# A change to a kernel

A Trainium2 kernel in raw Bass. Each change is traced through the code before it is run; then its result is given, and at the end why.

## The inputs

From the reference program:

~~~python
kernel_name = 'mk_conv_seq_d2_conv_nchw96_r4_8a7427'
~~~

The reference program's inputs, by name, type and shape:

~~~text
x: float32 [32, 24, 56, 56]
L0_conv_conv_w: float32 [24, 1, 7, 7]
L0_conv_conv_b: float32 [24]
L0_conv_ln_g: float32 [24]
L0_conv_ln_b: float32 [24]
L0_conv_w1: float32 [24, 96]
L0_conv_b1: float32 [96]
L0_conv_w2: float32 [96, 24]
L0_conv_b2: float32 [24]
L0_conv_layer_scale: float32 [24, 1, 1]
L1_conv_fc1_w: float32 [24, 24]
L1_conv_fc1_b: float32 [24]
L1_conv_fc1_s: float32 [24]
L1_conv_fc1_t: float32 [24]
L1_conv_ew: float32 [48, 48]
L1_conv_eb: float32 [48]
L1_conv_es: float32 [48]
L1_conv_et: float32 [48]
L1_conv_fc2_w: float32 [24, 48]
L1_conv_fc2_b: float32 [24]
L1_conv_fc2_s: float32 [24]
L1_conv_fc2_t: float32 [24]
~~~

## The kernel

This version passes the check below. Parts that the changes do not touch are left out, as marked.

~~~python
import concourse.bass as bass
import concourse.mybir as mybir
from contextlib import ExitStack
B, C, HW = 32, 24, 56
F = 4 * C
O = 2 * C
KS = 7
PAD = KS // 2
WS = 8
NN = WS * WS
NB = 8
NBP = 3
IMG = HW * HW
CHAN = C * IMG
G = 4
Q = B // (2 * G)
SR = WS
L = SR * HW
NS = HW // SR
NI = Q * NS
NSTEP = 2 * NI
WX = HW // WS
NBLK = 4
LB = L // NBLK
NU = NI * WX
W2 = HW // 2
NSH = (KS + 1) // 2
NCB = 4
ICH = B // 2
KC = 64 + HW
ZL = 2 * HW - 1
NEG = -16384.0
TAKEN = 2.0 ** 100
COLS = {}
# ... lines 35 to 44 left out
NCOL = _at
def build(nc, x, zfilt, params, out):
    F32, BF = mybir.dt.float32, mybir.dt.bfloat16
    ALU, ACT = mybir.AluOpType, mybir.ActivationFunctionType
    ctx = ExitStack()
    with ctx:
        def sb(name, shape, dt=F32):
            return ctx.enter_context(nc.sbuf_tensor(name, shape, dt))
        def sem(name):
            return ctx.enter_context(nc.semaphore(name))
        def at_least(eng, s, count):
            if isinstance(count, int) and count <= 0:
                return
            eng.wait_ge(s, count)
        conv_d = nc.dram_tensor("conv_d", (C, 2, HW, B, W2), F32, kind="Internal").ap()
        x1_d = nc.dram_tensor("x1_d", (NI, G, 2 * C, L), F32, kind="Internal").ap()
        par = sb("par", [128, NCOL])
        def P(name):
            a, n = COLS[name]
            return par[:, a:a + n]
        toep = [sb(f"toep{i}", [KC, NSH, KC]) for i in range(NCB)]
        xrow = [sb(f"xrow{i}", [KC, B, HW + 2 * PAD]) for i in range(NCB)]
        NBUF = 4
        ht = sb("ht", [128, NBUF, L])
# ... lines 69 to 84 left out
        wp = sb("wp", [128, G * O])
        wq = sb("wq", [128, G, 2, 2 * O])
        gb = sb("gb", [128, 1])
        f2 = sb("f2", [128, 64])
        c2 = sb("c2", [128, 1])
        identb = sb("identb", [128, 128], BF)
        nidentb = sb("nidentb", [128, 128], BF)
        unmark = sb("unmark", [128, 128], BF)
        prefb = sb("prefb", [128, 128], BF)
        negb = sb("negb", [128, G, NN], BF)
        i2b = sb("i2b", [128, NN], BF)
        x1t = ht[:, :, :].rearrange("p (b u) l -> p b u l", b=2)
        x1r = xt[:, :, :].rearrange("p (b u) l -> p b u l", b=2)
        outs = x1o[:, :, :].rearrange("p (b u) l -> p b u l", b=2)
        yb = sb("yb", [128, 2, WX, 2, NN])
        xa = sb("xa", [128, 2, WX, 2, NN])
        rnt = sb("rnt", [128, WX, 2, NN])
        xb = sb("xb", [128, 2, WX, 2, NN])
        xam = sb("xam", [128, 2, WX, 2, G, NN])
        sq2 = sb("sq2", [128, 2 * L])
        nv = sb("nv", [128, WX * G])
        rn = sb("rn", [128, WX * G])
        rne = sb("rne", [128, WX, G, 32])
        t8 = sb("t8", [128, 2 * G, NB])
        marked = sb("marked", [128, 2, G, NN], BF)
        mts = sb("mts", [128, G * NN], BF)
        slot = sb("slot", [128, 2, G, NN], BF)
        onehot = sb("onehot", [128, 2, G, NB, NN], BF)
        pb = sb("pb", [128, 2, 3, G, 2 * O], BF)
        red = sb("red", [2 * O, 2, 2, G, NN])
        red9 = sb("red9", [2 * O, 2, G, NN])
        qs = sb("qs", [2 * O, 2, G, NN])
        hq = sb("hq", [2 * O, 2, G, NN])
        gg = sb("gg", [2 * O, 2, G, NN])
        og = sb("og", [2 * O, 2, G, SR, WX, WS])
        bank = ctx.enter_context(nc.psum_tensor("bank", [128, 8, 512], F32))
        par_in, zeroed, mhalf_set, ready, lnb_dot, wq_set = sem("par_in"), sem("zeroed"), sem("mhalf_set"), sem("ready"), sem("lnb_dot"), sem("wq_set")
        conv_in = [sem(f"conv_in{i}") for i in range(NCB)]
        conv_dup = sem("conv_dup")
        conv_mm = sem("conv_mm")
        conv_evac_a, conv_evac_v = sem("conv_evac_a"), sem("conv_evac_v")
        conv_out = [sem(f"conv_out{i}") for i in range(NCB)]
        h_in = [sem(f"h_in{i}") for i in range(NBUF)]
        x_in = [sem(f"x_in{i}") for i in range(NBUF)]
        x1_out = [sem(f"x1_out{i}") for i in range(NBUF)]
        ctr_d, var_d, mm1_d, mm2_d = sem("ctr_d"), sem("var_d"), sem("mm1_d"), sem("mm2_d")
        sq_d, gelu_d, ve_d, pow_d, hn_d, x1_dn = (sem("sq_d"), sem("gelu_d"), sem("ve_d"), sem("pow_d"), sem("hn_d"),
                                                  sem("x1_dn"))
        hcs_d, rse_d, rb_d = sem("hcs_d"), sem("rse_d"), sem("rb_d")
        s = {}
        for name in ("fc1_mm", "y_done", "ysq_done", "norm_mm", "nv_done", "rn_done", "rne_done", "rn_mm", "rnt_done", "xa_done", "xasq_done",
                     "half_mm", "xb_done", "xam_done", "dist_mm", "p_mm", "hi_done", "res1_mm", "mid_done", "res2_mm", "lo_done", "t8_done",
                     "mark_done", "mt_mm", "mts_done", "slot_mm", "slot_done", "onehot_done", "onehot_pool", "gat_mm",
                     "red_done", "self_mm", "node_done", "q_done", "addq_done",
                     "geg_done", "og_done", "fc2_mm", "fc2_out", "fin_done"):
            s[name] = sem("g_" + name)
        x1t_in = [sem(f"x1t_in{i}") for i in range(2)]
        x1r_in = [sem(f"x1r_in{i}") for i in range(2)]
        final_out = [sem(f"final_out{i}") for i in range(2)]
        CL = ICH * W2
        block = ctx.enter_context(nc.Block())
        @block.sync
        def _(sp):
            sp.dma_start(par[:, :], params).then_inc(par_in, 16)
            sp.wait_ge(zeroed, 1)
            def load_channel(c, b):
                sp.dma_start(xrow[b][0:HW, :, PAD:PAD + HW], x[:, c, :, :].rearrange("b h w -> h b w")
                             ).then_inc(conv_in[b], 16)
                for pi, po, s0, kx0 in ((0, 0, 0, 0), (1, 1, 0, 0), (1, 0, 0, 1), (0, 1, 1, 1)):
                    src = zfilt[c, kx0:KS, 0:HW]
                    n = (KS - kx0 + 1) // 2
                    band = bass.AP(tensor=src.tensor, offset=src.offset, ap=[[1, HW], [2 * ZL, n], [1, HW]])
                    sp.dma_start(toep[b][64 * pi:64 * pi + HW, s0:s0 + n, 64 * po:64 * po + HW], band
                                 ).then_inc(conv_in[b], 16)
            def store_channel(c, b):
                sp.wait_ge(conv_evac_a, c + 1)
                sp.wait_ge(conv_evac_v, c + 1)
                for p in range(2):
                    sp.dma_start(conv_d[c, p, :, :, :].rearrange("h b v -> h (b v)"), cvo[b][64 * p:64 * p + HW, :]
                                 ).then_inc(conv_out[b], 16)
            for b in range(NCB):
                load_channel(b, b)
            with sp.Fori(0, C // NCB - 1) as j:
                for b in range(NCB):
                    sp.wait_ge(conv_mm, NCB * j + (b + 1))
                    load_channel(NCB * j + (NCB + b), b)
                    store_channel(NCB * j + b, b)
            for b in range(NCB):
                store_channel(C - NCB + b, b)
            for b in range(NCB):
                sp.wait_ge(conv_out[b], 32 * (C // NCB))
            sp.wait_ge(zeroed, 2)
            def load_h(m, r):
                i, u = m // 2, r % 2
                q, st = i // NS, i % NS
                at_least(sp, ctr_d, m - NBUF + 1)
                for g in range(G):
                    sp.dma_start(ht[32 * g:32 * g + C, r, :].rearrange("c (p h v) -> c p h v", p=2, v=W2),
                                 conv_d[:, :, bass.ds((NS - 1) * SR - SR * st, SR), 8 * q + 2 * g + u, :]
                                 ).then_inc(h_in[r], 16)
            def load_x(m, r):
                i, u = m // 2, r % 2
                q, st = i // NS, i % NS
                at_least(sp, x1_dn, m - NBUF + 1)
                for g in range(G):
                    sp.dma_start(xt[32 * g:32 * g + C, r, :],
                                 x[8 * q + 2 * g + u, :, bass.ts(st, SR), :].rearrange("c h w -> c (h w)")
                                 ).then_inc(x_in[r], 16)
            def store_step(m, r):
                i, u = m // 2, r % 2
                sp.wait_ge(x1_dn, m + 1)
                for g in range(G):
                    sp.dma_start(x1_d[i, g, u * C:(u + 1) * C, :], x1o[32 * g:32 * g + C, r, :]).then_inc(x1_out[r], 16)
            for r in range(NBUF):
                load_h(r, r)
            for r in range(NBUF):
                load_x(r, r)
            for r in range(NBUF):
                load_h(NBUF + r, r)
            with sp.Fori(0, NSTEP // NBUF - 2) as j:
                for r in range(NBUF):
                    store_step(NBUF * j + r, r)
                    load_x(NBUF * j + (NBUF + r), r)
                    load_h(NBUF * j + (2 * NBUF + r), r)
            for r in range(NBUF):
                store_step(NSTEP - 2 * NBUF + r, r)
                load_x(NSTEP - NBUF + r, r)
            def load_iter(i, b):
                at_least(sp, s["fc1_mm"], 2 * (i - 1))
                for g in range(G):
                    sp.dma_start(x1t[32 * g:32 * g + C, b, :, :],
                                 x1_d[i, g, :, :].rearrange("(u c) l -> c u l", u=2)).then_inc(x1t_in[b], 16)
            def load_res(i, b):
                at_least(sp, s["fin_done"], 2 * (i - 1))
                for h in range(2):
                    sp.dma_start(x1r[64 * h:64 * h + 2 * C, b, :, :],
                                 x1_d[i, h:G:2, :, :].rearrange("g p l -> p g l")).then_inc(x1r_in[b], 16)
            def store_iter(i, b):
                q, st = i // NS, i % NS
                sp.wait_ge(s["fin_done"], 2 * (i + 1))
                for h in range(2):
                    for gp in range(2):
                        dst = out[bass.ds(8 * q + 4 * gp + 2 * h, 2), :, bass.ts(st, SR), :]
                        sp.dma_start(dst.rearrange("b c h w -> (b c) (h w)"), outs[64 * h:64 * h + 2 * C, b, gp, :]
                                     ).then_inc(final_out[b], 16)
            for r in range(NBUF):
                sp.wait_ge(x1_out[r], 16 * G * (NSTEP // NBUF - 1))
            sp.wait_ge(ctr_d, NSTEP)
            for b in range(2):
                load_iter(b, b)
            for r in range(NBUF):
                store_step(NSTEP - NBUF + r, r)
            for b in range(2):
                load_res(b, b)
            load_iter(2, 0)
            for r in range(NBUF):
                sp.wait_ge(x1_out[r], 16 * G * (NSTEP // NBUF))
            with sp.Fori(0, NI // 2 - 2) as j:
                for b in range(2):
                    load_iter(2 * j + (b + 3), 1 - b)
                    store_iter(2 * j + b, b)
                    load_res(2 * j + (b + 2), b)
            load_iter(NI - 1, 1)
            for b in range(2):
                store_iter(NI - 4 + b, b)
                load_res(NI - 2 + b, b)
            for b in range(2):
                store_iter(NI - 2 + b, b)
            for b in range(2):
                sp.wait_ge(final_out[b], 64 * (NI // 2))
        @block.gpsimd
        def _(pool):
            for b in range(NCB):
                nc.gpsimd.memset(toep[b][:, :, :], 0.0)
                last = nc.gpsimd.memset(xrow[b][:, :, :], 0.0)
            last.then_inc(zeroed, 1)
            nc.gpsimd.memset(mhalf[:, :], -0.5).then_inc(mhalf_set, 1)
            nc.gpsimd.memset(rse[:, :, :, :, :], 0.0)
            nc.gpsimd.memset(rne[:, :, :, :], 1.0)
            for t in (ht, xt):
                last = nc.gpsimd.memset(t[:, :, :], 0.0)
            last.then_inc(zeroed, 1)
            nc.gpsimd.memset(xam[:, :, :, :, :, :], 0.0)
            nc.gpsimd.memset(pb[:, :, :, :, :], 0.0).then_inc(zeroed, 1)
            pool.wait_ge(mhalf_set, 1)
            def inv_std(m):
                pool.wait_ge(ve_d, m + 1)
                at_least(pool, rse_d, m)
                nc.gpsimd.tensor_tensor(rs[:, :], ve[:, :], mhalf[0:LB, 0:NBLK * G], ALU.pow).then_inc(pow_d, 1)
            inv_std(0)
            with pool.Fori(1, NSTEP) as m:
                inv_std(m)
            def inv_norm(i):
                pool.wait_ge(s["nv_done"], i + 1)
                at_least(pool, s["rne_done"], i)
                nc.gpsimd.tensor_tensor(rn[:, :], nv[:, :], mhalf[:, :], ALU.pow).then_inc(s["rn_done"], 1)
            def add_q(n, k):
                pool.wait_ge(s["q_done"], n + 1)
                pool.wait_ge(s["node_done"], n + 1)
                at_least(pool, s["geg_done"], n)
                nc.gpsimd.tensor_tensor(hq[:, :, :, :].rearrange("p h g i -> p h (g i)"),
                                        red9[:, :, :, :].rearrange("p h g i -> p h (g i)"),
                                        qs[:, k, :, :].rearrange("p g i -> p (g i)").unsqueeze(1).broadcast_to(
                                            [2 * O, 2, G * NN]), ALU.add).then_inc(s["addq_done"], 1)
            def some_onehot(n, k):
                for t in range(NB - NBP, NB):
                    last = nc.gpsimd.tensor_scalar(onehot[:, k, :, t, :], slot[:, k, :, :], float(t + 1 - 99), None,
                                                   ALU.is_equal)
                last.then_inc(s["onehot_pool"], 1)
            def scale_y(i, b, k):
                lo, hi = ((0, 4), (4, WX))[k]
                pool.wait_ge(s["rnt_done"], 2 * i + (k + 1))
                nc.gpsimd.tensor_tensor(xa[:, b, lo:hi, :, :].rearrange("p w u i -> p (w u i)"),
                                        rnt[:, lo:hi, :, :].rearrange("p w u i -> p (w u i)"),
                                        yb[:, b, lo:hi, :, :].rearrange("p w u i -> p (w u i)"), ALU.mult
                                        ).then_inc(s["xa_done"], 1)
            def add_x(i, b, old, gp):
                if gp == 0:
                    pool.wait_ge(x1r_in[b], 32 * (old + 1))
                pool.wait_ge(s["fc2_out"], 2 * i + (gp + 1))
                nc.gpsimd.tensor_tensor(outs[:, b, gp, :], outs[:, b, gp, :], x1r[:, b, gp, :], ALU.add
                                        ).then_inc(s["fin_done"], 1)
            def pool_slot(n, i, j, r, add=True, ahead1=True, pre=True, post=True):
# ... lines 308 to 323 left out
            for k in range(2):
                scale_y(0, 0, k)
            pool_slot(-1, -1, -1, 2 * WX - 1, add=False, pre=False, post=False)
            for n in range(3 * WX):
                pool_slot(n, n // WX, (n - WX) // (2 * WX), n % (2 * WX), add=n > 0, post=n >= WX)
            with pool.Fori(1, NI // 2 - 1) as j:
                for r in range(WX, 3 * WX):
                    pool_slot(2 * WX * j + r, 2 * j + r // WX, j, r % (2 * WX))
            for n in range(NU - WX, NU):
                pool_slot(n, NI - 1, NI // 2 - 1, n % (2 * WX), ahead1=n + 1 < NU, pre=False)
            add_q(NU - 1, 1)
            for gp in range(2):
                add_x(NI - 1, 1, NI // 2 - 1, gp)
        @block.scalar
        def _(act):
            act.wait_ge(par_in, 16)
            def conv_leave(j, b):
                act.wait_ge(conv_mm, NCB * j + (b + 1))
                at_least(act, conv_out[b], 32 * j)
                nc.scalar.activation(cvo[b][:, 0:CL], bank[0:KC, 2 * b, 0:CL], ACT.Identity,
                                     bias=P("conv_b")[0:KC, bass.ds(NCB * j + b, 1)], scale=1.0
                                     ).then_inc(conv_evac_a, 1)
            for b in range(NCB):
                conv_leave(0, b)
            with act.Fori(1, C // NCB) as j:
                for b in range(NCB):
                    conv_leave(j, b)
            def square(m, r):
                act.wait_ge(ctr_d, m + 1)
                nc.scalar.activation(sq[:, :], bank[:, 0, 0:L], ACT.Square).then_inc(sq_d, 1)
                at_least(act, hn_d, m - NBUF + 1)
                nc.scalar.copy(hcs[:, r % NBUF, :], bank[:, 0, 0:L]).then_inc(hcs_d, 1)
            def gelu(m, r):
                for t in range(3):
                    act.wait_ge(mm1_d, 3 * m + (t + 1))
                    nc.scalar.activation(gl[:, t, :], bank[:, 3 + t, 0:L], ACT.Gelu, bias=b1s[:, t:t + 1], scale=1.0
                                         ).then_inc(gelu_d, 1)
            act.wait_ge(ready, 1)
            act.wait_ge(zeroed, 3)
            for m in range(3):
                square(m, m)
            for m in range(NBUF):
                square(m + 3, m + 3)
                gelu(m, m)
            with act.Fori(1, NSTEP // NBUF - 1) as j:
                for r in range(NBUF):
                    square(NBUF * j + (r + 3), r + 3)
                    gelu(NBUF * j + r, r)
            for m in range(NSTEP - NBUF, NSTEP):
                if m + 3 < NSTEP:
                    square(m + 3, m + 3)
                gelu(m, m)
            def make_y(i, b):
                for u in range(2):
                    act.wait_ge(s["fc1_mm"], 2 * i + (u + 1))
                    nc.scalar.activation(yb[:, b, :, u, :], bank[:, 6 + u, 0:L].rearrange("p (w i) -> p w i", w=WX), ACT.Identity, bias=c1[:, 0:1],
                                         scale=P("s1")).then_inc(s["y_done"], 1)
            def square_y(i, b):
                act.wait_ge(s["y_done"], 2 * (i + 1))
                nc.scalar.activation(sq2[:, :], yb[:, b, :, :, :].rearrange("p w u i -> p (w u i)"), ACT.Square).then_inc(s["ysq_done"], 1)
            def square_xa(i, b):
                act.wait_ge(s["xa_done"], 2 * (i + 1))
                nc.scalar.activation(sq2[:, :], xa[:, b, :, :, :].rearrange("p w u i -> p (w u i)"), ACT.Square).then_inc(s["xasq_done"], 1)
            def take_norm(i, k):
                lo, hi = ((0, 4), (4, WX))[k]
                act.wait_ge(s["rn_mm"], 2 * i + (k + 1))
                nc.scalar.copy(rnt[:, lo:hi, :, :].rearrange("p w u i -> p (w u i)"),
                               bank[:, 6 + k, 0:(hi - lo) * 2 * NN]).then_inc(s["rnt_done"], 1)
            def take_xb(i, b, u):
                act.wait_ge(s["half_mm"], 2 * i + (u + 1))
                nc.scalar.copy(xb[:, b, :, :, :].rearrange("p w u i -> p (w u i)")[:, u * L:(u + 1) * L],
                               bank[:, 6 + u, 0:L]).then_inc(s["xb_done"], 1)
            def spread_xa(i, b, g):
                at_least(act, s["dist_mm"], WX * (i - 1))
                nc.scalar.copy(xam[32 * g:32 * g + 32, b, :, :, g, :].rearrange("p w u i -> p (w u) i"),
                               xa[32 * g:32 * g + 32, b, :, :, :].rearrange("p w u i -> p (w u) i")
                               ).then_inc(s["xam_done"], 1)
            def fc2_leave(i, b, old, gp):
                act.wait_ge(s["fc2_mm"], 2 * (2 * i + (gp + 1)))
                if gp == 0:
                    at_least(act, final_out[b], 64 * old)
                nc.scalar.activation(outs[:, b, gp, :], bank[:, 6 + gp, 0:L], ACT.Identity, bias=c2[:, 0:1], scale=1.0
                                     ).then_inc(s["fc2_out"], 1)
            def split(n, k, part, waits, done):
                act.wait_ge(waits, n + 1)
                src = bank[:, 3, 0:G * O].rearrange("p (g o) -> p g o", g=G)
                for u in range(2):
                    last = nc.scalar.copy(pb[64 * u:64 * u + 64, k, part, :, u * O:(u + 1) * O],
                                          src[64 * u:64 * u + 64, :, :])
                last.then_inc(done, 1)
            def act_slot(n, i, j, r, gather=True, add=True, ahead1=True, ahead2=True, pre=True, post=True, early=True):
# ... lines 415 to 423 left out
                if ahead2:
                    act.wait_ge(s["mt_mm"], n + 3)
                    nc.scalar.copy(mts[:, :], bank[:, 4, 0:G * NN]).then_inc(s["mts_done"], 1)
                if ahead1:
# ... lines 428 to 432 left out
                if add:
                    act.wait_ge(s["addq_done"], n)
                    at_least(act, s["og_done"], n - 1)
                    nc.scalar.activation(gg[:, :, :, :], hq[:, :, :, :], ACT.Gelu, bias=gb[0:2 * O, 0:1], scale=1.0
                                         ).then_inc(s["geg_done"], 1)
                if gather:
                    act.wait_ge(s["self_mm"], n + 1)
                    at_least(act, s["addq_done"], n - 1)
                    nc.scalar.copy(qs[:, r % 2, :, :].rearrange("p g i -> p (g i)"), bank[0:2 * O, 5, G * NN:2 * G * NN]
                                   ).then_inc(s["q_done"], 1)
                if ahead2:
                    act.wait_ge(s["slot_mm"], n + 3)
                    at_least(act, s["onehot_done"], n + 1)
                    if NBP:
                        at_least(act, s["onehot_pool"], n + 1)
                    nc.scalar.copy(slot[:, r % 2, :, :].rearrange("p g i -> p (g i)"), bank[:, 4, G * NN:2 * G * NN]
                                   ).then_inc(s["slot_done"], 1)
                if pre and wx in (2, 3):
                    for g in (2 * wx - 4, 2 * wx - 3):
                        spread_xa(i + 1, (b + 1) % 2, g)
                if pre and wx == 1:
                    take_norm(i + 1, 0)
                if pre and wx == 3:
                    take_xb(i + 1, (b + 1) % 2, 1)
                if post and wx in (4, 5):
                    fc2_leave(i - 1, (b + 1) % 2, j, wx - 4)
                if early and wx == 6:
                    make_y(i + 2, b)
            make_y(0, 0)
            square_y(0, 0)
            for k in range(2):
                take_norm(0, k)
            square_xa(0, 0)
            for u in range(2):
                take_xb(0, 0, u)
            for g in range(G):
                spread_xa(0, 0, g)
            act_slot(-2, -1, -1, 12, gather=False, add=False, ahead1=False, pre=False, post=False)
            act_slot(-1, -1, -1, 13, gather=False, add=False, pre=False, post=False)
            for n in range(3 * WX):
                act_slot(n, n // WX, (n - WX) // (2 * WX), n % (2 * WX), add=n > 0, post=n >= WX)
            with act.Fori(1, NI // 2 - 2) as j:
                for r in range(WX, 3 * WX):
                    act_slot(2 * WX * j + r, 2 * j + r // WX, j, r % (2 * WX))
            for n in range(NU - 3 * WX, NU):
                i = n // WX
                act_slot(n, i, (i - 1) // 2, n % (2 * WX), ahead1=n + 1 < NU, ahead2=n + 2 < NU, pre=i + 1 < NI,
                         early=i + 2 < NI)
            act_slot(NU, NI, 0, 0, gather=False, ahead1=False, ahead2=False, pre=False, post=False)
            for gp in range(2):
                fc2_leave(NI - 1, 1, NI // 2 - 1, gp)
        @block.vector
        def _(dve):
            dve.wait_ge(par_in, 16)
            def duplicate(j, b):
                dve.wait_ge(conv_in[b], 80 * (j + 1))
                nc.vector.tensor_copy(xrow[b][64:64 + HW, :, 0:HW + 2 * PAD - 1], xrow[b][0:HW, :, 1:HW + 2 * PAD]
                                      ).then_inc(conv_dup, 1)
            def conv_leave(j, b):
                dve.wait_ge(conv_mm, NCB * j + (b + 1))
                at_least(dve, conv_out[b], 32 * j)
                nc.vector.tensor_scalar(cvo[b][:, CL:2 * CL], bank[0:KC, 2 * b + 1, 0:CL],
                                        P("conv_b")[0:KC, bass.ds(NCB * j + b, 1)], None, ALU.add
                                        ).then_inc(conv_evac_v, 1)
            for b in range(NCB):
                duplicate(0, b)
            conv_leave(0, 0)
            with dve.Fori(1, C // NCB) as j:
                for b in range(NCB):
                    duplicate(j, b)
                    if b < NCB - 1:
                        conv_leave(j - 1, b + 1)
                    else:
                        conv_leave(j, 0)
            for b in range(1, NCB):
                conv_leave(C // NCB - 1, b)
            dve.wait_ge(lnb_dot, 1)
            nc.vector.tensor_tensor(b1s[:, :], bank[:, 6, 0:3], P("b1"), ALU.add)
            nc.vector.tensor_scalar(w1g[:, :, :].rearrange("p t m -> p (t m)"), P("w1"), P("ln_g"), None, ALU.mult)
            for t in range(3):
                nc.vector.tensor_tensor(w2s[:, t, :], P("w2")[:, 128 * t:128 * t + 128], P("ls_row"), ALU.mult)
            nc.vector.tensor_tensor(b2s[:, :], P("b2"), P("ls"), ALU.mult)
            nc.vector.scalar_tensor_tensor(c1[:, :], P("b1f"), P("s1"), P("t1"), ALU.mult, ALU.add)
            nc.vector.tensor_tensor(wp[:, :].rearrange("p (g o) -> p g o", g=G), P("wb").rearrange("p (g o) -> p g o", g=G),
                                    P("es_row").unsqueeze(1).broadcast_to([128, G, O]), ALU.mult)
            wqf = wq[:, :, :, :].rearrange("p g u m -> p (g u m)")
            nc.vector.tensor_tensor(wqf, P("wa_q"), P("wb_q"), ALU.subtract).then_inc(wq_set, 1)
            dve.wait_ge(wq_set, 1)
            wqv = wq[:, :, :, :].rearrange("p g u (v o) -> p (g u v) o", v=2)
            nc.vector.tensor_tensor(wqv, wqv, P("es_row").unsqueeze(1).broadcast_to([128, 4 * G, O]), ALU.mult)
            nc.vector.scalar_tensor_tensor(gb[:, :], P("eb"), P("es"), P("et"), ALU.mult, ALU.add)
            nc.vector.tensor_tensor(f2[:, :], P("fc2"), P("s2_row"), ALU.mult)
            nc.vector.scalar_tensor_tensor(c2[:, :], P("b2f"), P("s2"), P("t2"), ALU.mult, ALU.add)
            nc.vector.tensor_copy(identb[:, :], P("ident"))
            nc.vector.tensor_scalar(nidentb[:, :], P("ident"), -1.0, None, ALU.mult)
            nc.vector.tensor_scalar(unmark[:, :], P("ident"), 1.0 / TAKEN, None, ALU.mult)
            nc.vector.tensor_copy(prefb[:, :], P("prefix"))
            nc.vector.tensor_copy(negb[:, :, :], P("negi").unsqueeze(1).broadcast_to([128, G, NN]))
            nc.vector.tensor_copy(i2b[:, :], P("i2")).then_inc(ready, 1)
            dve.wait_ge(ready, 1)
            dve.wait_ge(zeroed, 2)
            def add_eps(m):
                dve.wait_ge(var_d, m + 1)
                at_least(dve, pow_d, m)
                nc.vector.tensor_scalar(ve[:, :], bank[0:LB, 2, 0:NBLK * G], 1e-5, None, ALU.add).then_inc(ve_d, 1)
            def spread_std(m, r):
                dve.wait_ge(pow_d, m + 1)
                at_least(dve, rb_d, m - 1)
                nc.vector.tensor_copy(rse[:, r % 2, :, :, 0:C].rearrange("p k g c -> p (k g) c"),
                                      rs[:, :].unsqueeze(2).broadcast_to([LB, NBLK * G, C])).then_inc(rse_d, 1)
            def normalise(m, r):
                dve.wait_ge(rb_d, m + 1)
                dve.wait_ge(hcs_d, m + 1)
                at_least(dve, mm1_d, 3 * (m - 1))
                nc.vector.tensor_tensor(hn[:, r % 2, :], bank[:, 1, 0:L], hcs[:, r % NBUF, :], ALU.mult
                                        ).then_inc(hn_d, 1)
            def residual(m, r, old):
                dve.wait_ge(mm2_d, m + 1)
                dve.wait_ge(x_in[r % NBUF], 16 * G * (old + 1))
                at_least(dve, x1_out[r % NBUF], 16 * G * old)
                nc.vector.scalar_tensor_tensor(x1o[:, r % NBUF, :], bank[:, 6 + r % 2, 0:L], b2s[:, 0:1],
                                               xt[:, r % NBUF, :], ALU.add, ALU.add).then_inc(x1_dn, 1)
            def mlp_slot(m, r, old, first=False):
                end = NSTEP if isinstance(m, int) else 1 << 30
                now = m if isinstance(m, int) else 0
                if not first:
                    residual(m - 1, (r - 1) % NBUF, old)
                if now + 2 < end:
                    spread_std(m + 2, r)
                if now + 1 < end:
                    normalise(m + 1, r + 1)
                if now + 3 < end:
                    add_eps(m + 3)
            add_eps(0)
            spread_std(0, 0)
            add_eps(1)
            spread_std(1, 1)
            normalise(0, 0)
            add_eps(2)
            for m in range(NBUF):
                mlp_slot(m, m, 0, first=m == 0)
            mlp_slot(NBUF, 0, 0)
            with dve.Fori(1, NSTEP // NBUF - 1) as j:
                for r in range(1, NBUF + 1):
                    mlp_slot(NBUF * j + r, r, j)
# ... lines 578 to 580 left out
            def norms(i):
                dve.wait_ge(s["norm_mm"], i + 1)
                at_least(dve, s["rn_done"], i)
                nc.vector.tensor_scalar(nv[:, :], bank[:, 6, 0:WX * G], 1e-24, None, ALU.max).then_inc(s["nv_done"], 1)
            def spread_norm(i):
                dve.wait_ge(s["rn_done"], i + 1)
                at_least(dve, s["rn_mm"], i)
                nc.vector.tensor_copy(rne[:, :, :, 0:C].rearrange("p w g c -> p (w g) c"),
                                      rn[:, :].unsqueeze(2).broadcast_to([128, WX * G, C])).then_inc(s["rne_done"], 1)
            def dist_of(t):
                return bank[:, 2, t * NN:(t + 1) * NN]
            def top8(k):
                for t in range(G):
                    nc.vector.max(t8[:, G * k + t, :], dist_of(t)).then_inc(s["t8_done"], 1)
            def mark8(n, k):
                for t in range(G):
                    nc.vector.match_replace(marked[:, k, t, :], t8[:, G * k + t, :], dist_of(t), TAKEN
                                            ).then_inc(s["mark_done"], 1)
            def make_onehot(n, k):
                dve.wait_ge(s["slot_done"], n + 1)
                for t in range(NB - NBP):
                    last = nc.vector.tensor_scalar(onehot[:, k, :, t, :], slot[:, k, :, :], float(t + 1 - 99), None,
                                                   ALU.is_equal)
                last.then_inc(s["onehot_done"], 1)
            def reduce(n, k, g, top8s=0):
                dve.wait_ge(s["gat_mm"], G * n + (g + 1))
                src = bank[0:2 * O, g % 2, :].rearrange("p (k i) -> p i k", k=NB)
                for h, op in enumerate((ALU.max, ALU.min)):
                    if h == 1:
                        at_least(dve, s["t8_done"], top8s)
                    nc.vector.tensor_reduce(red[:, k, h, g, :], src, axis=mybir.AxisListType.X, op=op
                                            ).then_inc(s["red_done"], 1)
            def with_self(n, k):
                dve.wait_ge(s["q_done"], n + 1)
                dve.wait_ge(s["red_done"], 2 * G * (n + 1))
                at_least(dve, s["addq_done"], n)
                for h, op in enumerate((ALU.max, ALU.min)):
                    last = nc.vector.tensor_tensor(red9[:, h, :, :].rearrange("p g i -> p (g i)"),
                                                   red[:, k, h, :, :].rearrange("p g i -> p (g i)"),
                                                   bank[0:2 * O, 5, 0:G * NN], op)
                last.then_inc(s["node_done"], 1)
            def best(n, i, wx, b, first):
                dve.wait_ge(s["geg_done"], n + 1)
                if wx == 0 and not first:
                    dve.wait_ge(s["fc2_mm"], G * (i - 1))
                nc.vector.tensor_tensor(og[:, b, :, :, wx, :],
                                        gg[:, 0, :, :].rearrange("p g (r c) -> p g r c", c=WS),
                                        gg[:, 1, :, :].rearrange("p g (r c) -> p g r c", c=WS), ALU.max
                                        ).then_inc(s["og_done"], 1)
# ... lines 630 to 659 left out
            for n in (-3, -2, -1):
                dve_slot(n, -1, n + 2 * WX, gather=False, ahead1=False, pre=False)
            make_onehot(0, 0)
            for n in range(3 * WX):
                dve_slot(n, n // WX, n % (2 * WX), first=n < 2 * WX)
            with dve.Fori(1, NI // 2 - 1) as j:
                for r in range(WX, 3 * WX):
                    dve_slot(2 * WX * j + r, 2 * j + r // WX, r % (2 * WX))
            for n in range(NU - WX, NU):
                dve_slot(n, NI - 1, n % (2 * WX), ahead1=n + 1 < NU, ahead3=n + 3 < NU, pre=False)
            with_self(NU - 1, 1)
            for n in (NU - 2, NU - 1):
                best(n, NI - 1, n % WX, 1, False)
        @block.tensor
        def _(pe):
            mm = nc.tensor.matmul
            def conv_channel(j, b):
                pe.wait_ge(conv_dup, NCB * j + (b + 1))
                at_least(pe, conv_evac_a, NCB * j + (b - NCB + 1))
                at_least(pe, conv_evac_v, NCB * j + (b - NCB + 1))
                for sh in range(NSH):
                    for ch in range(2):
                        last = mm(bank[0:KC, 2 * b + ch, 0:CL].rearrange("p (b v) -> p b v", v=W2), toep[b][:, sh, :],
                                  xrow[b][:, ICH * ch:ICH * (ch + 1), 2 * sh:2 * sh + HW - 1:2],
                                  start=sh == 0, stop=sh == NSH - 1)
                last.then_inc(conv_mm, 1)
            for b in range(NCB):
                conv_channel(0, b)
            with pe.Fori(1, C // NCB) as j:
                for b in range(NCB):
                    conv_channel(j, b)
            pe.wait_ge(par_in, 16)
            pe.wait_ge(conv_evac_v, C)
            pe.wait_ge(conv_evac_a, C)
            for t in range(3):
                last = mm(bank[:, 6, t:t + 1], P("w1")[:, 128 * t:128 * t + 128], P("ln_b"), start=True, stop=True)
            last.then_inc(lnb_dot, 1)
            pe.wait_ge(ready, 1)
            pe.wait_ge(zeroed, 2)
            def centre(m, r, old):
                pe.wait_ge(h_in[r % NBUF], 16 * G * (old + 1))
                at_least(pe, hcs_d, m)
                mm(bank[:, 0, 0:L].rearrange("c (h v p) -> c h v p", p=2, v=W2), P("center"),
                   ht[:, r % NBUF, :].rearrange("c (p h v) -> c h v p", p=2, v=W2)[:, ::-1, :, :], start=True, stop=True
                   ).then_inc(ctr_d, 1)
            def variance(m):
                pe.wait_ge(sq_d, m + 1)
                at_least(pe, ve_d, m)
                for k in range(NBLK):
                    last = mm(bank[0:LB, 2, G * k:G * k + G], sq[:, LB * k:LB * k + LB], P("mean4"), start=True, stop=True)
                last.then_inc(var_d, 1)
            def turn_std(m, r):
                pe.wait_ge(rse_d, m + 1)
                at_least(pe, hn_d, m)
                for k in range(NBLK):
                    last = mm(bank[:, 1, LB * k:LB * k + LB], rse[:, r % 2, k, :, :].rearrange("p g c -> p (g c)"),
                              P("ident")[0:LB, 0:LB], start=True, stop=True)
                last.then_inc(rb_d, 1)
            def expand(m, r):
                pe.wait_ge(hn_d, m + 1)
                for t in range(3):
                    at_least(pe, gelu_d, 3 * (m - 1) + (t + 1))
                    mm(bank[:, 3 + t, 0:L], w1g[:, t, :], hn[:, r % 2, :], start=True, stop=True).then_inc(mm1_d, 1)
            def contract(m, r):
                at_least(pe, x1_dn, m - 1)
                for t in range(3):
                    pe.wait_ge(gelu_d, 3 * m + (t + 1))
                    last = mm(bank[:, 6 + r % 2, 0:L], w2s[:, t, :], gl[:, t, :], start=t == 0, stop=t == 2)
                last.then_inc(mm2_d, 1)
            def mlp_slot(m, r, j, first=False):
                end = NSTEP if isinstance(m, int) else 1 << 30
                now = m if isinstance(m, int) else 0
                if not first:
                    contract(m - 1, r - 1)
                if now + 3 < end:
                    centre(m + 3, r + 3, j + (r + 3) // NBUF)
                expand(m, r)
                if now + 1 < end:
                    turn_std(m + 1, r + 1)
                if now + 3 < end:
                    variance(m + 3)
            for m in range(3):
                centre(m, m, 0)
                variance(m)
            turn_std(0, 0)
            for m in range(NBUF):
                mlp_slot(m, m, 0, first=m == 0)
            with pe.Fori(1, NSTEP // NBUF - 1) as j:
                for r in range(NBUF):
                    mlp_slot(NBUF * j + r, r, j)
            for r in range(NBUF):
                mlp_slot(NSTEP - NBUF + r, r, NSTEP // NBUF - 1)
            contract(NSTEP - 1, NSTEP - 1)
            pe.wait_ge(x1_dn, NSTEP)
            pe.wait_ge(zeroed, 3)
            def fc1(i, b, old, u):
                if u == 0:
                    pe.wait_ge(x1t_in[b], 64 * (old + 1))
                at_least(pe, s["fc2_out"], 2 * (i - 2) + (u - 1))
                mm(bank[:, 6 + u, 0:L].rearrange("p (w r c) -> p w r c", w=WX, c=WS), P("fc1"),
                   x1t[:, b, u, :].rearrange("p (r w c) -> p w r c", w=WX, c=WS), start=True, stop=True
                   ).then_inc(s["fc1_mm"], 1)
            def norm(i):
                pe.wait_ge(s["ysq_done"], i + 1)
                for w in range(WX):
                    last = mm(bank[:, 6, G * w:G * w + G], sq2[:, 128 * w:128 * w + 128], P("norm4"), start=True, stop=True)
                last.then_inc(s["norm_mm"], 1)
            def turn_norm(i, windows):
                pe.wait_ge(s["rne_done"], i + 1)
                for w in windows:
                    last = mm(bank[:, 6 + w // 4, 128 * (w % 4):128 * (w % 4) + 128],
                              rne[:, w, :, :].rearrange("p g c -> p (g c)"), P("ident"), start=True, stop=True)
                    if w in (3, WX - 1):
                        last.then_inc(s["rn_mm"], 1)
            def halfsq(i, b, u, part):
                if part == 0:
                    at_least(pe, s["rnt_done"], 2 * (i + 1))
                    pe.wait_ge(s["xa_done"], 2 * (i + 1))
                    mm(bank[:, 6 + u, 0:L], P("chan"), xa[:, b, :, :, :].rearrange("p w u i -> p (w u i)")[:, L * u:L * u + L],
                       start=True, stop=False)
                else:
                    pe.wait_ge(s["xasq_done"], i + 1)
                    mm(bank[:, 6 + u, 0:L], P("halfsq"), sq2[:, L * u:L * u + L], start=False, stop=True
                       ).then_inc(s["half_mm"], 1)
            def fc2(i, b, g):
                if g == 0:
                    pe.wait_ge(s["og_done"], WX * (i + 1))
                    at_least(pe, s["xb_done"], 2 * (min(i + 3, NI) if isinstance(i, int) else i + 3))
                mm(bank[64 * (g % 2):64 * (g % 2) + 64, 6 + g // 2, 0:L], f2[0:2 * O, :],
                   og[:, b, g, :, :, :].rearrange("p r w c -> p (r w c)"), start=True, stop=True
                   ).then_inc(s["fc2_mm"], 1)
            def dist(n, i, b, wx):
                pe.wait_ge(s["xb_done"], 2 * (i + 1))
# ... lines 793 to 803 left out
            def project(n, i, b, wx):
                pe.wait_ge(s["y_done"], 2 * (i + 1))
                at_least(pe, s["lo_done"], n)
                both = yb[:, b, wx, :, :].rearrange("p u i -> p (u i)")
                mm(bank[:, 3, 0:G * O], both, wp[:, :], start=True, stop=False, skip_group_check=True
                   ).then_inc(s["p_mm"], 1)
            def subtract(n, k, part, waits, done):
                pe.wait_ge(waits, n + 1)
                for u in range(2):
                    last = mm(bank[:, 3, 0:G * O].rearrange("p (g o) -> p g o", g=G), nidentb[:, :],
                              pb[:, k, part, :, u * O:(u + 1) * O], start=False, stop=part == 1 and u == 1,
                              skip_group_check=True)
                last.then_inc(done, 1)
            def transpose(n, k):
                pe.wait_ge(s["mark_done"], G * (n + 1))
                at_least(pe, s["slot_done"], n)
                for gp in range(2):
                    last = mm(bank[:, 4, 128 * gp:128 * gp + 128],
                              marked[:, k, 2 * gp:2 * gp + 2, :].rearrange("p u j -> p (u j)"), unmark[:, :],
                              start=True, stop=True)
                last.then_inc(s["mt_mm"], 1)
            def ranks(n):
                pe.wait_ge(s["mts_done"], n + 1)
                mm(bank[:, 4, 256:512], prefb[:, :], mts[:, :], start=True, stop=True).then_inc(s["slot_mm"], 1)
            def gather(n, k, g):
                if g == 0:
                    pe.wait_ge(s["onehot_done"], n + 1)
                    if NBP:
                        pe.wait_ge(s["onehot_pool"], n + 1)
                    pe.wait_ge(s["lo_done"], n + 1)
                at_least(pe, s["red_done"], 2 * (G * n + (g - 1)))
                for part in range(3):
                    last = mm(bank[0:2 * O, g % 2, :], pb[:, k, part, g, :],
                              onehot[:, k, g, :, :].rearrange("p k i -> p (k i)"), start=part == 0, stop=part == 2)
                last.then_inc(s["gat_mm"], 1)
            def self_and_q(n, k, b, wx, groups):
                at_least(pe, s["node_done"], n)
                at_least(pe, s["q_done"], n)
                for g in groups:
                    for part in range(3):
                        mm(bank[0:2 * O, 5, g * NN:(g + 1) * NN], pb[:, k, part, g, :], i2b[:, :], start=part == 0,
                           stop=part == 2)
                    for u in range(2):
                        last = mm(bank[0:2 * O, 5, (G + g) * NN:(G + g + 1) * NN], wq[:, g, u, :],
                                  yb[:, b, wx, u, :], start=u == 0, stop=u == 1)
                    if g == G - 1:
                        last.then_inc(s["self_mm"], 1)
# ... lines 851 to 913 left out
            for r in range(2 * WX):
                pe_slot(r, r // WX, 0, r, post=r >= WX)
            with pe.Fori(1, NI // 2 - 1) as j:
                for r in range(2 * WX):
                    pe_slot(2 * WX * j + r, 2 * j + r // WX, j, r)
# ... lines 919 to 924 left out
def kernel(**inputs):
    import numpy as np
    import concourse.bacc as bacc
    from concourse import mybir as mb
    from concourse.bass_utils import run_bass_kernel_spmd
    a = {k: np.asarray(v) for k, v in inputs.items()}
    par = np.zeros((128, NCOL), np.float32)
    def P(name):
        at, n = COLS[name]
        return par[:, at:at + n]
# ... lines 935 to 980 left out
    z = np.zeros((C, KS, ZL), np.float32)
    z[:, :, HW - 1 - PAD:HW + PAD] = a["L0_conv_conv_w"].reshape(C, KS, KS).transpose(0, 2, 1)
    nc = bacc.Bacc("TRN2", target_bir_lowering=False, num_devices=1)
    arrays = {"x": np.ascontiguousarray(a["x"]), "zfilt": z, "params": par}
    args = [nc.dram_tensor("in_" + n, v.shape, mb.dt.float32, kind="ExternalInput").ap() for n, v in arrays.items()]
    args.append(nc.dram_tensor("out0", (B, C, HW, HW), mb.dt.float32, kind="ExternalOutput").ap())
# ... lines 987 to 990 left out
~~~

## The check

Each version is built for the chip and then run in the instruction-level simulator with its race detector on. The run must end, and the outputs must be finite and agree with the reference within bounds. A version can fail by a data race, a semaphore race, a deadlock, NaN or inf, wrong values, a read of memory that it has not written, or a refusal by the build. The simulator fills memory that was never written with NaN and refuses most reads of bytes that still belong to an earlier tile. The race detector takes semaphore waits and drains, with what follows from them, as order. Queue order serves between TensorE's matmuls and transposes, except in the row-tile case below; on another engine it does not order a compute instruction's write after an earlier compute instruction's read, whatever the distance. It also counts as data races, when nothing orders them, two engines on one PSUM bank and 32-partition quadrant, reads included; two matmuls from different row tiles of one tiling mode into one bank and quadrant; and two Pool instructions in which different Q7 cores both read or both write the same 16 partitions, the cores being counted from each operand's start partition. A wait on an engine's compute instruction covers its earlier compute instructions. Most reads of SBUF or PSUM bytes last written under another tensor's name are refused, padding included.

## Change 1, to the kernel above

~~~diff
--- before.py
+++ after.py
@@ -120,7 +120,7 @@
         bank = ctx.enter_context(nc.psum_tensor("bank", [128, 8, 512], F32))
         par_in, zeroed, mhalf_set, ready, lnb_dot, wq_set = sem("par_in"), sem("zeroed"), sem("mhalf_set"), sem("ready"), sem("lnb_dot"), sem("wq_set")
         conv_in = [sem(f"conv_in{i}") for i in range(NCB)]
-        conv_dup = sem("conv_dup")
+        conv_dup, conv_zeroed, toep_zeroed = sem("conv_dup"), sem("conv_zeroed"), sem("toep_zeroed")
         conv_mm = sem("conv_mm")
         conv_evac_a, conv_evac_v = sem("conv_evac_a"), sem("conv_evac_v")
         conv_out = [sem(f"conv_out{i}") for i in range(NCB)]
@@ -146,7 +146,6 @@
         @block.sync
         def _(sp):
             sp.dma_start(par[:, :], params).then_inc(par_in, 16)
-            sp.wait_ge(zeroed, 1)
             def load_channel(c, b):
                 sp.dma_start(xrow[b][0:HW, :, PAD:PAD + HW], x[:, c, :, :].rearrange("b h w -> h b w")
                              ).then_inc(conv_in[b], 16)
@@ -163,6 +162,8 @@
                     sp.dma_start(conv_d[c, p, :, :, :].rearrange("h b v -> h (b v)"), cvo[b][64 * p:64 * p + HW, :]
                                  ).then_inc(conv_out[b], 16)
             for b in range(NCB):
+                sp.wait_ge(conv_zeroed, b + 1)
+                sp.wait_ge(toep_zeroed, b + 1)
                 load_channel(b, b)
             with sp.Fori(0, C // NCB - 1) as j:
                 for b in range(NCB):
@@ -173,7 +174,7 @@
                 store_channel(C - NCB + b, b)
             for b in range(NCB):
                 sp.wait_ge(conv_out[b], 32 * (C // NCB))
-            sp.wait_ge(zeroed, 2)
+            sp.wait_ge(zeroed, 1)
             def load_h(m, r):
                 i, u = m // 2, r % 2
                 q, st = i // NS, i % NS
@@ -255,9 +256,7 @@
         @block.gpsimd
         def _(pool):
             for b in range(NCB):
-                nc.gpsimd.memset(toep[b][:, :, :], 0.0)
-                last = nc.gpsimd.memset(xrow[b][:, :, :], 0.0)
-            last.then_inc(zeroed, 1)
+                nc.gpsimd.memset(xrow[b][:, :, :], 0.0).then_inc(conv_zeroed, 1)
             nc.gpsimd.memset(mhalf[:, :], -0.5).then_inc(mhalf_set, 1)
             nc.gpsimd.memset(rse[:, :, :, :, :], 0.0)
             nc.gpsimd.memset(rne[:, :, :, :], 1.0)
@@ -359,7 +358,7 @@
                     nc.scalar.activation(gl[:, t, :], bank[:, 3 + t, 0:L], ACT.Gelu, bias=b1s[:, t:t + 1], scale=1.0
                                          ).then_inc(gelu_d, 1)
             act.wait_ge(ready, 1)
-            act.wait_ge(zeroed, 3)
+            act.wait_ge(zeroed, 2)
             for m in range(3):
                 square(m, m)
             for m in range(NBUF):
@@ -483,7 +482,8 @@
                 fc2_leave(NI - 1, 1, NI // 2 - 1, gp)
         @block.vector
         def _(dve):
-            dve.wait_ge(par_in, 16)
+            for b in range(NCB):
+                nc.vector.memset(toep[b][:, :, :], 0.0).then_inc(toep_zeroed, 1)
             def duplicate(j, b):
                 dve.wait_ge(conv_in[b], 80 * (j + 1))
                 nc.vector.tensor_copy(xrow[b][64:64 + HW, :, 0:HW + 2 * PAD - 1], xrow[b][0:HW, :, 1:HW + 2 * PAD]
@@ -494,16 +494,20 @@
                 nc.vector.tensor_scalar(cvo[b][:, CL:2 * CL], bank[0:KC, 2 * b + 1, 0:CL],
                                         P("conv_b")[0:KC, bass.ds(NCB * j + b, 1)], None, ALU.add
                                         ).then_inc(conv_evac_v, 1)
+            dve.wait_ge(par_in, 16)
             for b in range(NCB):
                 duplicate(0, b)
             conv_leave(0, 0)
-            with dve.Fori(1, C // NCB) as j:
+            def conv_round(j):
                 for b in range(NCB):
                     duplicate(j, b)
                     if b < NCB - 1:
                         conv_leave(j - 1, b + 1)
                     else:
                         conv_leave(j, 0)
+            conv_round(1)
+            with dve.Fori(2, C // NCB) as j:
+                conv_round(j)
             for b in range(1, NCB):
                 conv_leave(C // NCB - 1, b)
             dve.wait_ge(lnb_dot, 1)
@@ -530,7 +534,7 @@
             nc.vector.tensor_copy(negb[:, :, :], P("negi").unsqueeze(1).broadcast_to([128, G, NN]))
             nc.vector.tensor_copy(i2b[:, :], P("i2")).then_inc(ready, 1)
             dve.wait_ge(ready, 1)
-            dve.wait_ge(zeroed, 2)
+            dve.wait_ge(zeroed, 1)
             def add_eps(m):
                 dve.wait_ge(var_d, m + 1)
                 at_least(dve, pow_d, m)
@@ -695,7 +699,7 @@
                 last = mm(bank[:, 6, t:t + 1], P("w1")[:, 128 * t:128 * t + 128], P("ln_b"), start=True, stop=True)
             last.then_inc(lnb_dot, 1)
             pe.wait_ge(ready, 1)
-            pe.wait_ge(zeroed, 2)
+            pe.wait_ge(zeroed, 1)
             def centre(m, r, old):
                 pe.wait_ge(h_in[r % NBUF], 16 * G * (old + 1))
                 at_least(pe, hcs_d, m)
@@ -751,7 +755,7 @@
                 mlp_slot(NSTEP - NBUF + r, r, NSTEP // NBUF - 1)
             contract(NSTEP - 1, NSTEP - 1)
             pe.wait_ge(x1_dn, NSTEP)
-            pe.wait_ge(zeroed, 3)
+            pe.wait_ge(zeroed, 2)
             def fc1(i, b, old, u):
                 if u == 0:
                     pe.wait_ge(x1t_in[b], 64 * (old + 1))
~~~

### Trace

1. The hunks, in order.
 - Semaphore names: `conv_zeroed` and `toep_zeroed` are added beside `conv_dup`.
 - sync: the wait `zeroed` 1 before the channel loads goes.
 - sync: the first loop over b gains the waits `conv_zeroed` b+1 and `toep_zeroed` b+1.
 - sync: the wait before `load_h` goes from `zeroed` 2 to 1.
 - gpsimd: the four `toep` memsets go. Each `xrow` memset increments `conv_zeroed`, and one increment of `zeroed` is lost.
 - scalar: `zeroed` 3 becomes 2.
 - vector: four `toep` memsets with `toep_zeroed` are put first, and the `par_in` wait moves below the helpers.
 - vector: round j=1 of the convolution loop is peeled as `conv_round(1)`, and the loop runs from 2.
 - vector: `zeroed` 2 becomes 1.
 - tensor: `zeroed` 2 becomes 1, and 3 becomes 2.

2. Are the semaphores within the limit? The fixed ones are 6 in the first line, 4 `conv_in`, `conv_dup`, `conv_mm`, 2 evacuations, 4 `conv_out`, 4 `h_in`, 4 `x_in`, 4 `x1_out`, 4+6+3 named, 40 in `s`, and 6 in pairs. That is 89, and 91 after the change. The Trainium skill's overview gives 256 per NeuronCore. No buffer is added, so no space sum changes.

3. Who increments `zeroed` now? Pool does it after the `ht` and `xt` memsets (value 1) and after `pb` (value 2). Before, these were values 2 and 3.
 - sync wants `ht`/`xt` before `load_h` and waits 1.
 - vector wants `xt`, and also `rse` and `rne`, memset earlier on Pool. It waits 1.
 - tensor wants the `ht` padding partitions 24 to 31 of each group before `centre`. It waits 1.
 - scalar waits 2, covering `xam` and `pb`, which it writes in `spread_xa` and `split`.
 - tensor waits 2 before the second phase reads `pb`.
 
 Each printed wait is reduced by exactly one, matching the removed increment. A wait still at 3 would never be met, since only two increments are printed. None of the printed ones is left at 3. Among the omitted ranges are slot bodies and loop tails, on which nothing is assumed.

4. Does value 1 cover both `ht` and `xt`? `last` is the `xt` memset. The check's rule is that a wait on an engine's compute instruction covers its earlier compute instructions, so `ht`, `rse`, `rne`, `mhalf` and the four `xrow` memsets are covered too.

5. The `xrow` bytes. The Pool memset covers [120, 32, 62] of `xrow[b]` and increments `conv_zeroed` to b+1. For b=0, sync waits 1, then writes partitions 0:56, columns 3:59. For b=3 it waits 4. The four increments come from one engine in order, so value b+1 can only be reached by memset b. The DMA write is therefore ordered after the memset of the same buffer.

6. Does `duplicate(0, b)` on vector race with the Pool memset, since vector itself waits on no `conv_zeroed`? It writes partitions 64:120, columns 0:61, and reads columns 1:62 of partitions 0:56. It first runs `dve.wait_ge(conv_in[b], 80 * (j + 1))`. Five DMAs of 16 give 80, all issued by sync after its `conv_zeroed` wait for b. The chain memset, sync wait, DMA, `conv_in`, duplicate gives the order. Column 61 of the upper half stays zero from the memset and is never unwritten.

7. The `toep` bytes. The vector memset covers [120, 4, 120] per buffer and increments `toep_zeroed`. Sync waits b+1 before the four band DMAs into `toep[b]`. Partitions 56:64 and the columns outside the bands keep zeros. Tensor reads `toep[b]` after `conv_dup` b+1. That increment belongs to a vector instruction behind both the memset and the wait for 80, so memset bytes and DMA bytes are both ordered before the matmul.

8. Could a `toep_zeroed` or `conv_zeroed` wait be met by a different increment? Each semaphore has one producer engine. Values 1 to 4 are reached in program order there and nothing clears them. In the sync loop, later loads wait only for `conv_mm` of the channel four earlier. With j=0, b=0 that is `conv_mm` 1. That matmul is already behind all zeroing of buffer 0, and no memset recurs.

9. Can the start hang? The first vector instructions are four memsets with no wait, and the first Pool ones are the `xrow` memsets with no wait. Sync issues the `par` load first and then waits for both. Nothing in either producer depends on sync before those increments. The vector `par_in` wait is met by that first DMA. No cycle forms.

10. Does moving `par_in` leave a parameter read unguarded? The memsets use an immediate. `duplicate` comes after the wait, and `conv_leave` reads `P("conv_b")` after it. Every later vector read is also behind it.

11. Vector and Pool now run memsets together. The Trainium skill's SBUF page says a conflict on the shared port pair is an exclusive lock, which delays the second instruction and is not a fault. The buffers `toep` and `xrow` are separate allocations. Neither memset has two SBUF inputs, so the Vector hang condition does not arise. All Pool memsets printed here whose shapes are printed start at partition 0, and the ones kept are unchanged in form. `memset` of fp32 in SBUF is legal on vector.

12. The peel. C // NCB is 6. The old loop ran j=1..5; the new code runs 1 and then 2..5.
 - At j=1, `duplicate(1, 0)` waits `conv_in[0]` 160.
 - `conv_leave(0, 1)` waits `conv_mm` 2. Its `conv_out` count is 0, so `at_least` returns, as a wait on 0 would have held anyway.
 - b=1 and b=2 leave channels 2 and 3. b=3 runs `conv_leave(1, 0)`: `conv_mm` 5, `conv_out[0]` 32, column 4 of `conv_b`.
 - At j=2, `conv_leave(1, 1)` waits `conv_mm` 6 and `conv_out[1]` 32.
 - At j=5, the last round ends with `conv_leave(5, 0)`, and the tail leaves b=1..3 of round 5.
 
 The vector evacuations total 1+4+16+3 = 24, the count that `pe.wait_ge(conv_evac_v, C)` needs. The duplicates total 4+4+16 = 24 as well.

13. Does the peel starve anyone? `duplicate(1, 0)` needs channel 4 loaded, which sync issues after `conv_mm` 1, before its `store_channel(0, 0)`. Sync then needs `conv_evac_v` 1, already given by `conv_leave(0, 0)`. Its next load, for b=1, needs `conv_mm` 2, and that needs only `conv_dup` 2. `duplicate(1, 1)` follows `conv_leave(0, 1)`, which also needs only `conv_mm` 2. The order is that of the old loop with no new dependency.

14. Is an unguarded WAW left on `xrow` at reload? The load for channel 4 follows `conv_mm` 1, which follows duplicate 0. Both reads of the old contents are finished. The new duplicate overwrites the upper half behind `conv_in[0]` 160, which itself is behind `conv_mm` 1.

15. Weighing. No fault is found. The riskiest new access is the band DMA into a `toep` buffer now zeroed by another engine, closed by `sp.wait_ge(toep_zeroed, b + 1)`. Next is the vector write to `xrow[b]`, closed by the `conv_in` wait. The small remaining risk lies in the omitted ranges and in how the builder takes the peeled constants. The forecast is that the version passes.

Verdict before the run: it passes the check (chance of passing: 95 in 100).

### Result

The version passed the check.

## Why change 1 passed

A near version failed with a data race:

~~~text
RaceCondition: Serialization hazard (Pool instruction with Q7 core 2 writing SBUF partitions 32-47 then Pool instruction with Q7 core 0 writing SBUF partitions 32-47): the earlier instruction is Pool instruction #7 and engine Pool is only synchronized with Pool instructions through #4 when the current instruction issues; two Q7 cores both reading, or both writing, the same 16 SBUF partitions at the same time can corrupt data and hang the Pool engine (seen on trn2 hardware). Make the Pool engine wait for the earlier instruction's completion before it issues the current one.
Earlier instruction:
[cut]
~~~

From that version to this one:

~~~diff
--- before.py
+++ after.py
@@ -121,5 +121,5 @@
         par_in, zeroed, mhalf_set, ready, lnb_dot, wq_set = sem("par_in"), sem("zeroed"), sem("mhalf_set"), sem("ready"), sem("lnb_dot"), sem("wq_set")
         conv_in = [sem(f"conv_in{i}") for i in range(NCB)]
-        conv_dup, conv_zeroed = sem("conv_dup"), sem("conv_zeroed")
+        conv_dup, conv_zeroed, toep_zeroed = sem("conv_dup"), sem("conv_zeroed"), sem("toep_zeroed")
         conv_mm = sem("conv_mm")
         conv_evac_a, conv_evac_v = sem("conv_evac_a"), sem("conv_evac_v")
@@ -164,4 +164,5 @@
             for b in range(NCB):
                 sp.wait_ge(conv_zeroed, b + 1)
+                sp.wait_ge(toep_zeroed, b + 1)
                 load_channel(b, b)
             with sp.Fori(0, C // NCB - 1) as j:
@@ -256,8 +257,5 @@
         def _(pool):
             for b in range(NCB):
-                nc.gpsimd.memset(toep[b][:, :, :], 0.0)
-                nc.gpsimd.memset(xrow[b][:, :, 0:PAD], 0.0)
-                nc.gpsimd.memset(xrow[b][:, :, HW + PAD:HW + 2 * PAD], 0.0)
-                nc.gpsimd.memset(xrow[b][32:64, :, PAD:HW + PAD], 0.0).then_inc(conv_zeroed, 1)
+                nc.gpsimd.memset(xrow[b][:, :, :], 0.0).then_inc(conv_zeroed, 1)
             nc.gpsimd.memset(mhalf[:, :], -0.5).then_inc(mhalf_set, 1)
             nc.gpsimd.memset(rse[:, :, :, :, :], 0.0)
@@ -485,5 +483,6 @@
         @block.vector
         def _(dve):
-            dve.wait_ge(par_in, 16)
+            for b in range(NCB):
+                nc.vector.memset(toep[b][:, :, :], 0.0).then_inc(toep_zeroed, 1)
             def duplicate(j, b):
                 dve.wait_ge(conv_in[b], 80 * (j + 1))
@@ -496,4 +495,5 @@
                                         P("conv_b")[0:KC, bass.ds(NCB * j + b, 1)], None, ALU.add
                                         ).then_inc(conv_evac_v, 1)
+            dve.wait_ge(par_in, 16)
             for b in range(NCB):
                 duplicate(0, b)
~~~

The easiest place to break was the start partition of the Pool memsets. The check's rule is that two Pool instructions race when nothing orders them and different Q7 cores both write the same 16 partitions, with the cores counted from each operand's start partition. The GPSIMD page adds that consecutive Pool instructions are no barrier between cores.

The near version zeroed `xrow` in pieces, one of them `nc.gpsimd.memset(xrow[b][32:64, :, PAD:HW + PAD], 0.0)`. That operand starts at partition 32, so core 0 writes partitions 32-47. In the memsets over `toep[b]` or the pad columns, which start at 0, core 2 writes them. The message names core 2 and then core 0 on 32-47, with no wait between. The part of the message shown does not give the operands. The later one is likely this slice and the earlier one likely a pad-column memset just before it.

Here `nc.gpsimd.memset(xrow[b][:, :, :], 0.0).then_inc(conv_zeroed, 1)` starts at 0, as do the other printed Pool memsets, so one core keeps each group of 16 partitions. `toep` moved to the vector engine, and its writes are ordered before the loads by `sp.wait_ge(toep_zeroed, b + 1)`. `sp.wait_ge(conv_zeroed, b + 1)` does the same for `xrow`.

The trace in hindsight. The forecast was right. Steps 5 to 7 decided the new ordering, through the two sync waits and `conv_in` 80. Step 11 noted that the memsets start at partition 0 but drew no conclusion about which Q7 core writes which partitions, the risk that broke the near version.

The recount agrees: 89 then 91 semaphores, `zeroed` reaching 2, and 24 vector evacuations and 24 duplicates.

Steps 3, 11 and 15 leave the omitted ranges open. The pass settles for the simulator that no `zeroed` wait hangs and that the peeled round builds. A run on the chip is not run.

To carry over. When Pool memsets are split or moved, compare the start partition of each with that of its unsynchronised Pool neighbours: different starts can put different Q7 cores on the same 16 partitions, even in separate columns or buffers. When zeroing moves to another engine, check that the loading queue waits on that engine's own semaphore for each buffer.
